# A change to a kernel

A Trainium2 kernel in raw Bass. Each change is traced through the code before it is run; then its result is given, and at the end why.

## The inputs

The reference program's inputs, by name, type and shape:

~~~text
x: float32 [2, 64, 1024]
ctx_4096: float32 [2, 1024, 1024]
L0_xattn_x1_scale: float32 [1]
L0_xattn_x1_zp: float32 [1]
L0_xattn_x2_scale: float32 [1]
L0_xattn_x2_zp: float32 [1]
L0_attn_wq: float32 [1024, 1024]
L0_attn_bq: float32 [1024]
L0_attn_wk: float32 [1024, 256]
L0_attn_bk: float32 [256]
L0_attn_wv: float32 [1024, 256]
L0_attn_bv: float32 [256]
L0_ffn_A: float32 [64, 16, 1024]
L0_ffn_B: float32 [64, 1024, 16]
L0_ffn_Wr: float32 [64, 1024]
L1_xattn_affine_w: float32 [16]
L1_xattn_affine_b: float32 [1]
L1_attn_Wq: float32 [1024, 1024]
L1_attn_Wk: float32 [1024, 256]
L1_attn_Wv: float32 [1024, 256]
L1_attn_Wo: float32 [1024, 1024]
L1_ffn_route_w: float32 [8, 1024]
L1_ffn_A: float32 [8, 16, 1024]
L1_ffn_Bw: float32 [8, 1024, 16]
~~~

## The kernel

This version passes the check below. Parts that the changes do not touch are left out, as marked.

~~~python
from contextlib import ExitStack
import numpy as np
import concourse.bass as bass
from concourse import mybir
F32 = mybir.dt.float32
BF16 = mybir.dt.bfloat16
U32 = mybir.dt.uint32
ALU = mybir.AluOpType
ACT = mybir.ActivationFunctionType
AX = mybir.AxisListType
P = 128
NB = 2
S = 64
D = 1024
KT = D // P
HALF = 512
H, KV, DH = 32, 8, 32
DKV = KV * DH
NPTS = 1024
NN = 16
TILES = NB * NPTS // P
PTP = 64
KROWS = 24
LO, HI = 128, 8
EXPERTS, RANK = 64, 16
EXP1 = 8
SCALING0 = 2.0
QMAX = 255.0
QMID = 128.0
MAGIC = 12582912.0
EPS = 1e-5
ATTN_SCALE = float(1.0 / np.sqrt(np.float32(DH)))
LOWEST = -3.0e38
ONEHOT_AT = {1: 2, 2: 3, 3: 4, 4: 5, 5: 6, 6: 7}
MASKED = -1.0e30
NORM_OF = (0, 1, 2, 4, 5)
C_ID, C_COS, C_SIN, C_MASK, C_IOTA, C_PCOL, C_SELJ, C_SELK = 0, 128, 160, 192, 256, 264, 265, 273
C_ALL = 289
def shape_constants():
# ... lines 40 to 45 left out
    c[:, C_COS:C_COS + DH] = np.tile(np.cos(ang), (1, 2))
# ... lines 47 to 56 left out
def build(nc, A, out):
    with ExitStack() as ctx:
        sems = {}
        def sem(name):
            if name not in sems:
                sems[name] = ctx.enter_context(nc.semaphore(name))
            return sems[name]
        def sb(name, shape, dt=F32):
            return ctx.enter_context(nc.sbuf_tensor(name, shape, dt))
        ring = sb("ring", [P, 4 * 2048])
        arc = sb("arc", [P, 8192])
        ard = sb("ard", [P, 8192])
        are = sb("are", [P, 12288])
# ... lines 70 to 91 left out
        lof = sb("lof", [P, P])
        loT = sb("loT", [P, P], BF16)
        rt = sb("rt", [P, 6 * EXPERTS])
        tbl = bufZ[:, 0:192].rearrange("p (t c) -> p t c", t=3)
        tpart = sb("tpart", [P, 3, 64], BF16)
        wsel = sb("wsel", [P, 24])
        veps = sb("veps", [P, 1])
        bperm = sb("bperm", [P, 2, HALF])
        onesr = bufY[0:1, 1536:1536 + P]
        xout = bufX[:, 0:D]
        ident = cst[:, C_ID:C_ID + P]
        cosb = cst[:, C_COS:C_COS + DH]
        sinb = cst[:, C_SIN:C_SIN + DH]
# ... lines 105 to 109 left out
        dist_ps = ctx.enter_context(nc.psum_tensor("dist_ps", [P, NPTS], F32))
        bank = [dist_ps[:, 0:HALF], dist_ps[:, HALF:NPTS]] + [
            ctx.enter_context(nc.psum_tensor(f"bank{i}", [P, HALF], F32))[:, :] for i in range(2, 8)]
        c2 = arc[:, :].bitcast(BF16).rearrange("p (b k n) -> p b k n", b=NB, k=KT)
        BT = arc[:, :].rearrange("p (c n) -> p c n", c=KT)
        Wo = arc[:, :].rearrange("p (k n) -> p k n", k=KT)
        AT = ard[:, :].rearrange("p (k n) -> p k n", k=KT)
        Wq1 = ard[:, :].rearrange("p (k n) -> p k n", k=KT)
        W0 = are[:, :].rearrange("p (k n) -> p k n", k=KT)
        Wkv1 = are[:, 8192:12288].rearrange("p (k n) -> p k n", k=KT)
        LOb = [are[:, 0:8192].bitcast(BF16), ring[:, :].bitcast(BF16)]
        a1raw = are[:, 8192:9216]
        b1raw = are[:, 9216:10240].rearrange("p (k i r) -> p k i r", k=EXP1, i=8)
        rwraw = are[0:EXP1, 10240:11264]
        wrraw = ard[0:EXPERTS, 0:1024]
        slot = [ring[:, 2048 * i:2048 * i + 2048] for i in range(4)]
# ... lines 126 to 129 left out
        kTt = bufZ[:, 1024:1280].rearrange("p (a m) -> p a m", a=2)
        PT = bufX[:, :].rearrange("p (r c m) -> p r c m", r=4, c=4)
        BT1 = knn_d[:, :]
        gcopy = [bufZ[:, 256 + HALF * i:256 + HALF * (i + 1)] for i in range(2)]
        masked = [bufX[:, HALF * i:HALF * (i + 1)] for i in range(4)]
        knn_L = knn_rows[0:KROWS, 0:NPTS].bitcast(BF16).rearrange("r (b n) -> r b n", b=NB)
        knn_R = knn_rows[0:KROWS, NPTS:2 * NPTS].bitcast(BF16).rearrange("r (b n) -> r b n", b=NB)
# ... lines 137 to 143 left out
        def layer_weights(l):
            if l == 0:
                return (lambda k, h: W0[:, k, h * HALF:(h + 1) * HALF], lambda k: W0[:, k, D:D + DKV],
                        lambda k: W0[:, k, D + DKV:D + 2 * DKV])
            return (lambda k, h: Wq1[:, k, h * HALF:(h + 1) * HALF], lambda k: Wkv1[:, k, 0:DKV],
                    lambda k: Wkv1[:, k, DKV:2 * DKV])
        ctx_v = A["ctx_4096"].rearrange("b (k p) n -> b p k n", p=P)
        out_v = out.rearrange("b s d -> (b s) d")
        xy_scratch = nc.dram_tensor("xy_scratch", (5, 2 * NB, NPTS), BF16, kind="Internal").ap()
        sq_scratch = nc.dram_tensor("sq_scratch", (3, NB, NPTS), BF16, kind="Internal").ap()
        lo_scratch = nc.dram_tensor("lo_scratch", (NB, P, P), BF16, kind="Internal").ap()
        block = ctx.enter_context(nc.Block())
        @block.sync
        def _(sp):
            def load(dst, src, name):
                sp.dma_start(dst, src).then_inc(sem(name), 16)
            for b in range(NB):
                load(pts[:, 0:2, b * NPTS // PTP:(b + 1) * NPTS // PTP],
                     A["ctx_4096"][b, 0:2, :].rearrange("c (p i) -> p c i", p=PTP), "ld_xy")
            def load_ctx(i):
                if i >= 4:
                    sp.wait_ge(sem("c2_ready"), i - 3)
                b, kp = i // 4, i % 4
                load(slot[i % 4].rearrange("p (k n) -> p k n", k=2), ctx_v[b, :, 2 * kp:2 * kp + 2, :], f"ld_ctx{i}")
            load_ctx(0)
            sp.wait_ge(sem("parts_ready"), 3)
            sp.dma_start(xy_scratch.rearrange("t r (p i) -> p (t r) i", p=PTP),
                         xyp.rearrange("p t c (b i) -> p (t c b) i", b=NB)).then_inc(sem("parts_out"), 16)
            sp.dma_start(sq_scratch.rearrange("t r (p i) -> p (t r) i", p=PTP),
                         sqp.rearrange("p t (b i) -> p (t b) i", b=NB)).then_inc(sem("parts_out"), 16)
            load_ctx(1)
            sp.wait_ge(sem("knn_rows_set"), 2)
            sp.wait_ge(sem("parts_out"), 32)
            xy = xy_scratch.rearrange("t (c b) n -> (t c) b n", c=2)
            for r in range(3):
# ... lines 179 to 187 left out
            for i in range(4):
                sp.wait_ge(sem("c2_ready"), 5 + i)
                load(slot[i].rearrange("p (c n) -> p c n", c=2),
                     A["L0_ffn_A"].rearrange("(c k) r d -> (k r) c d", c=KT)[:, 2 * i:2 * i + 2, :], f"ld_a{i}")
            for i in range(4):
                sp.wait_ge(sem("prep_filled"), 4 * i + 4)
                load(slot[i].rearrange("p (k n) -> p k n", k=16),
                     A["L0_ffn_B"].rearrange("k (p i) r -> p k (i r)", i=8)[:, 16 * i:16 * i + 16, :], f"ld_b{i}")
            sp.wait_ge(sem("qkv_done"), 1)
            load(a1raw, A["L1_ffn_A"].rearrange("e r d -> (e r) d"), "ld_f1")
            load(b1raw.rearrange("p k i r -> p k (i r)"), A["L1_ffn_Bw"].rearrange("k (p i) r -> p k (i r)", i=8), "ld_f1")
            load(rwraw, A["L1_ffn_route_w"], "ld_f1")
            sp.wait_ge(sem("h0_filled"), 2)
            load(Wq1, A["L1_attn_Wq"].rearrange("(k p) n -> p k n", p=P), "ld_wq")
            sp.wait_ge(sem("ffn0_filled"), 2)
            load(Wo, A["L1_attn_Wo"].rearrange("(k p) n -> p k n", p=P), "ld_wo")
            sp.wait_ge(sem("f1_filled"), 5)
            load(Wkv1[:, :, 0:DKV], A["L1_attn_Wk"].rearrange("(k p) n -> p k n", p=P), "ld_wk")
            load(Wkv1[:, :, DKV:2 * DKV], A["L1_attn_Wv"].rearrange("(k p) n -> p k n", p=P), "ld_wv")
            sp.wait_ge(sem("out_ready"), 2)
            sp.dma_start(out_v, xout).then_inc(sem("stored"), 16)
            sp.wait_ge(sem("stored"), 16)
        @block.tensor
        def _(pe):
            mm, tp = nc.tensor.matmul, nc.tensor.transpose
            def dist(t):
                b, u, n4 = t // 8, (t // 4) % 2, t % 4
                if t == 0:
                    pe.wait_ge(sem("ld_knn"), 8 * 16)
                if t:
                    pe.wait_ge(sem("dist_free"), t)
                q = knn_L[:, b, :].rearrange("r (u i n) -> r u n i", u=2, n=4)[:, u, n4, :]
                for h in range(2):
                    m = mm(bank[h][:, :], q, knn_R[:, b, h * HALF:(h + 1) * HALF], start=True, stop=True)
                m.then_inc(sem("dist_ready"), 1)
            def transpose_x(n):
                for h in range(2):
                    pe.wait_ge(sem("xn_ready"), 2 * NORM_OF[n] + h + 1)
                    for k in range(4 * h, 4 * h + 4):
                        m = tp(bank[2 + h][:, (k % 4) * P:(k % 4 + 1) * P], xn[:, k * P:(k + 1) * P], ident)
                    m.then_inc(sem("xnT_filled"), 1)
            def prep(g, bk):
                s, j = (g // 4) % 4, g % 4
                if g >= 16:
                    pe.wait_ge(sem("perm_ready"), g - 15)
                elif j == 0:
                    pe.wait_ge(sem(f"ld_a{s}"), 16)
                for q in range(4):
                    if g < 16:
                        k, c = 2 * j + q // 2, q % 2
                        src = slot[s][:, c * D + k * P:c * D + (k + 1) * P]
                    else:
                        src = bperm[:, g % 2, q * P:(q + 1) * P]
                    m = tp(bank[bk][:, q * P:(q + 1) * P], src, ident)
                m.then_inc(sem("prep_filled"), 1)
            def preps(first, n, banks):
                for i in range(n):
                    if i >= len(banks):
                        pe.wait_ge(sem("prep_evac"), first + i - len(banks) + 1)
                    prep(first + i, banks[i % len(banks)])
            def qkv(l, at):
# ... lines 249 to 262 left out
            def transpose_low(b):
                pe.wait_ge(sem("lo_ready"), b + 1)
                tp(bank[7][:, P:2 * P], lof[:, :], ident).then_inc(sem("loT_filled"), 1)
            def attention(l, at, prep_a, prep_b):
                qkv(l, at)
                if prep_a:
                    pe.wait_ge(sem("ld_wr"), 16)
                    for k in range(KT):
                        m = tp(bank[4][:, k * EXPERTS:(k + 1) * EXPERTS], wrraw[:, k * P:(k + 1) * P],
                               ident[0:EXPERTS, 0:EXPERTS])
                    m.then_inc(sem("wrT_filled"), 1)
                    dist(7)
                    preps(*prep_a)
                    pe.wait_ge(sem("prep_evac"), prep_a[0] + prep_a[1])
                pe.wait_ge(sem("rope_done"), 3 * (l + 1))
                for h in range(2):
                    for c in range(4):
                        m = tp(bank[2 + h][:, c * P:(c + 1) * P], bufX[:, (4 * h + c) * P:(4 * h + c + 1) * P], ident)
                    m.then_inc(sem("qT_filled"), 1)
                for a in range(2):
                    m = tp(bank[6][:, a * P:(a + 1) * P], bufX[:, D + a * P:D + (a + 1) * P], ident)
                m.then_inc(sem("kT_filled"), 1)
                pe.wait_ge(sem("qkT_ready"), 3 * (l + 1))
                def scores(r):
                    for a in range(2):
                        for j in range(4):
                            for b in range(NB):
                                m = mm(bank[2 + r][S * b:S * b + S, (4 * a + j) * S:(4 * a + j + 1) * S],
                                       qT[32 * r:32 * r + 32, 4 * a + j, S * b:S * b + S],
                                       kTt[32 * r:32 * r + 32, a, S * b:S * b + S], start=True, stop=True)
                    m.then_inc(sem("scores_filled"), 1)
                def probs_transposed(r):
                    pe.wait_ge(sem("probs_ready"), 4 * l + r + 1)
                    for c in range(4):
                        m = tp(bank[2 + r][:, c * P:(c + 1) * P], bufY[:, r * HALF + c * P:r * HALF + (c + 1) * P], ident)
                    m.then_inc(sem("PT_filled"), 1)
                for r in range(3):
                    scores(r)
                if l == 0:
                    scores(3)
                    dist(8)
                    pe.wait_ge(sem("v_ready"), 4)
                    preps(*prep_b)
                    dist(9)
                    probs_transposed(0)
                    pe.wait_ge(sem("prep_evac"), prep_b[0] + prep_b[1])
                else:
                    probs_transposed(0)
                    scores(3)
                pe.wait_ge(sem("v_ready"), 4 * (l + 1))
                for r in range(4):
                    if r < 3:
                        probs_transposed(r + 1)
                    pe.wait_ge(sem("PT_ready"), 4 * l + r + 1)
                    for c in range(4):
                        g = 4 * (c // 2) + r
                        o = (2 * g + c % 2) * DH
                        for dup in range(2):
                            for b in range(NB):
                                m = mm(bank[6 + dup][S * b:S * b + S, o:o + DH],
                                       PT[S * dup:S * dup + S, r, c, S * b:S * b + S],
                                       vsb[S * dup:S * dup + S, b, g * DH:(g + 1) * DH], start=True, stop=True)
                m.then_inc(sem("attn_filled"), 1)
# ... lines 326 to 354 left out
            for h in range(2):
                for k in range(KT):
                    if k == 2:
                        dist(11 + h)
                    m = mm(bank[4 + h][:, :], xnTk[:, k, :], AT[:, k, h * HALF:(h + 1) * HALF],
                           start=(k == 0), stop=(k == KT - 1))
                m.then_inc(sem("h0_filled"), 1)
            preps(24, 8, (2, 3))
            dist(13)
            pe.wait_ge(sem("prep_evac"), 32)
            pe.wait_ge(sem("hg_ready"), 2)
            for h in range(2):
# ... lines 367 to 369 left out
            pe.wait_ge(sem("hgT_ready"), 2)
            for h in range(2):
                for c in range(KT):
                    if c == 2:
                        dist(14 + h)
                    m = mm(bank[6 + h][:, :], xnTk[:, c, :], BT[:, c, h * HALF:(h + 1) * HALF],
                           start=(c == 0), stop=(c == KT - 1))
                m.then_inc(sem("ffn0_filled"), 1)
            pe.wait_ge(sem("ld_f1"), 48)
            for h in range(2):
                for k in range(4):
                    m = tp(bank[2 + h][:, k * P:(k + 1) * P], a1raw[:, (4 * h + k) * P:(4 * h + k + 1) * P], ident)
                m.then_inc(sem("f1_filled"), 1)
            for h in range(2):
                pe.wait_ge(sem("perm_ready"), 17 + h)
                for i in range(4):
                    m = tp(bank[4 + h][:, i * P:(i + 1) * P], bperm[:, h, i * P:(i + 1) * P], ident)
                m.then_inc(sem("f1_filled"), 1)
            pe.wait_ge(sem("xn_ready"), 8)
            pe.wait_ge(sem("wsel_ready"), 1)
# ... lines 390 to 392 left out
            for k in range(KT):
                m = tp(bank[7][:, k * EXP1:(k + 1) * EXP1], rwraw[:, k * P:(k + 1) * P], ident[0:EXP1, 0:EXP1])
            m.then_inc(sem("f1_filled"), 1)
            pe.wait_ge(sem("f1_evac"), 5)
            transpose_low(1)
            pe.wait_ge(sem("table_ready"), 1)
            for g in range(TILES):
                b = g // 8
                if g % 2 == 0:
                    pe.wait_ge(sem("onehot_ready"), g // 2 + 1)
                if g >= 4:
                    pe.wait_ge(sem("gather_copied") if g % 2 else sem("gather_masked"), g // 2 - 1)
                for kk in range(NN):
                    blk = (g % 8) * NN + kk
# ... lines 407 to 411 left out
            R = bufY[:, 0:D].rearrange("p (u j m) -> p u j m", u=2, j=4)
# ... lines 413 to 421 left out
            for h in range(2):
                for c in range(4):
                    m = tp(bank[2 + h][:, c * P:(c + 1) * P], xn[:, (4 * h + c) * P:(4 * h + c + 1) * P], ident)
                m.then_inc(sem("oT_filled"), 1)
            pe.wait_ge(sem("ld_wo"), 16)
            pe.wait_ge(sem("oT_ready"), 2)
            for h in range(2):
# ... lines 429 to 437 left out
            pe.wait_ge(sem("wh_ready"), 1)
            tp(bank[7][:, 0:P], xn[:, 0:P], ident).then_inc(sem("whT_filled"), 1)
            pe.wait_ge(sem("whT_ready"), 1)
            for h in range(2):
# ... lines 442 to 444 left out
        def _(act):
            cp = nc.scalar.copy
            def scale_ctx(i):
                act.wait_ge(sem(f"ld_ctx{i}"), 16)
                nc.scalar.activation(slot[i % 4], slot[i % 4], ACT.Relu, bias=z2, scale=r2)\
                    .then_inc(sem("ctx_scaled"), 1)
            def permute(g):
                if g < 16:
                    s, j = g // 4, g % 4
                    if j == 0:
                        act.wait_ge(sem(f"ld_b{s}"), 16)
                    src = slot[s].rearrange("p (c k i r) -> p c i k r", c=2, k=8, i=8)[:, j // 2, 4 * (j % 2):4 * (j % 2) + 4]
                else:
                    src = b1raw.rearrange("p k i r -> p i k r")[:, 4 * (g - 16):4 * (g - 16) + 4]
                if g >= 2:
                    act.wait_ge(sem("prep_filled"), 16 + g - 1)
                cp(bperm[:, g % 2, :].rearrange("p (i k r) -> p i k r", i=4, k=8), src).then_inc(sem("perm_ready"), 1)
            def evac_preps(first, n, banks):
                if first >= 16:
                    permute(first - 16)
                    permute(first - 15)
                for i in range(n):
                    g, bk = first + i, banks[i % len(banks)]
                    act.wait_ge(sem("prep_filled"), g + 1)
                    s, j = (g // 4) % 4, g % 4
                    if g < 16:
                        dst = AT[:, 2 * j:2 * j + 2, 256 * s:256 * s + 256]
                        src = bank[bk][:, :].rearrange("p (k n) -> p k n", k=2)
                    else:
                        dst = BT[:, 2 * s + j // 2, (j % 2) * HALF:(j % 2 + 1) * HALF]
                        src = bank[bk][:, :]
                    cp(dst, src).then_inc(sem("prep_evac"), 1)
                    if g >= 16 and i + 2 < n:
                        permute(g - 14)
            def attention(l, prep_a, prep_b):
                if prep_a:
                    act.wait_ge(sem("wrT_filled"), 1)
                    cp(wrT[:, :, :].rearrange("p k e -> p (k e)"), bank[4][:, :]).then_inc(sem("wrT_ready"), 1)
                    evac_preps(*prep_a)
                act.wait_ge(sem("qkv_done"), l + 1)
                for b in range(NB):
                    for dup in range(2):
                        cp(vsb[S * dup:S * dup + S, b, :], bank[7][S * b:S * b + S, 0:DKV]).then_inc(sem("v_ready"), 1)
                for h in range(2):
                    act.wait_ge(sem("qT_filled"), 2 * l + h + 1)
                    cp(bufZ[:, h * HALF:(h + 1) * HALF], bank[2 + h][:, :]).then_inc(sem("qkT_ready"), 1)
                act.wait_ge(sem("kT_filled"), l + 1)
                cp(bufZ[:, D:D + 2 * P], bank[6][:, 0:2 * P]).then_inc(sem("qkT_ready"), 1)
                def exponentials(r):
                    act.wait_ge(sem("scores_shifted"), 4 * l + r + 1)
                    p = bufY[:, r * HALF:(r + 1) * HALF]
                    nc.scalar.activation(p, p, ACT.Exp, scale=ATTN_SCALE).then_inc(sem("probs_ready"), 1)
                def evac_probs(r):
                    act.wait_ge(sem("PT_filled"), 4 * l + r + 1)
                    cp(bufX[:, r * HALF:(r + 1) * HALF], bank[2 + r][:, :]).then_inc(sem("PT_ready"), 1)
                exponentials(0)
                exponentials(1)
                if l == 0:
                    exponentials(2)
                    exponentials(3)
                    evac_preps(*prep_b)
                    for r in range(4):
                        evac_probs(r)
                else:
                    for r in range(2):
                        evac_probs(r)
                        exponentials(2 + r)
                    evac_probs(2)
                    evac_probs(3)
            def load(dst, src, name):
                act.dma_start(dst, src).then_inc(sem(name), 16)
            load(x[:, :], A["x"].rearrange("b s d -> (b s) d"), "ld_x")
            for i, n in enumerate(("L0_xattn_x1_scale", "L0_xattn_x1_zp", "L0_xattn_x2_scale", "L0_xattn_x2_zp")):
# ... lines 518 to 527 left out
            for h in range(2):
                act.wait_ge(sem("xnT_filled"), h + 1)
                for b in range(NB):
                    src = bank[2 + h][:, :].rearrange("p (k m) -> p k m", k=4)[:, :, S * b:S * b + S]
                    cp(c1T[:, 4 * h:4 * h + 4, b, S * b:S * b + S], src).then_inc(sem("xnT_ready"), 1)
            for i in range(2, 8):
                scale_ctx(i)
# ... lines 535 to 541 left out
            def evac_stage(n):
                for h in range(2):
                    act.wait_ge(sem("xnT_filled"), 2 * n + h + 1)
                    cp(xnT[:, h * HALF:(h + 1) * HALF], bank[2 + h][:, :]).then_inc(sem("xnT_ready"), 1)
            evac_stage(1)
            attention(0, (0, 8, (2, 3)), (8, 8, (6, 7)))
            evac_preps(16, 8, (2, 3, 4, 5))
            evac_stage(2)
            act.wait_ge(sem("loT_filled"), 1)
            cp(loT[:, :], bank[7][:, P:2 * P]).then_inc(sem("loT_ready"), 1)
            act.wait_ge(sem("route_top"), 1)
            nc.scalar.activation(rt[:, 256:320], rt[:, 0:64], ACT.Exp, bias=rstd[:, 2:3]).then_inc(sem("route_exp"), 1)
            evac_preps(24, 8, (2, 3))
            for h in range(2):
                act.wait_ge(sem("hgT_filled"), h + 1)
                cp(xnT[:, h * HALF:(h + 1) * HALF], bank[2 + h][:, :]).then_inc(sem("hgT_ready"), 1)
            act.wait_ge(sem("ld_f1"), 48)
            permute(16)
            permute(17)
            act.wait_ge(sem("dist_ready"), TILES)
            for h in range(2):
                act.wait_ge(sem("f1_filled"), h + 1)
                cp(w1T[:, 4 * h:4 * h + 4, EXP1:EXP1 + P], bank[2 + h][:, :].rearrange("p (k n) -> p k n", k=4))\
                    .then_inc(sem("f1_evac"), 1)
            act.wait_ge(sem("tile_done"), TILES)
            for h in range(2):
                act.wait_ge(sem("f1_filled"), h + 3)
                cp(BT1[:, h * HALF:(h + 1) * HALF], bank[4 + h][:, :]).then_inc(sem("f1_evac"), 1)
            act.wait_ge(sem("f1_filled"), 5)
            cp(w1T[:, :, 0:EXP1], bank[7][:, 0:KT * EXP1].rearrange("p (k n) -> p k n", k=KT)).then_inc(sem("f1_evac"), 1)
            act.wait_ge(sem("loT_filled"), 2)
            act.wait_ge(sem("flat_done"), 16)
            cp(loT[:, :], bank[7][:, P:2 * P]).then_inc(sem("loT_ready"), 1)
            for p in range(TILES // 2):
                act.wait_ge(sem("gather_filled"), 2 * p + 2)
                if p >= 2:
                    act.wait_ge(sem("pool_masked"), p - 1)
                cp(gcopy[p % 2], bank[3 + 2 * (p % 2)][:, :]).then_inc(sem("gather_copied"), 1)
            evac_stage(3)
            attention(1, None, None)
            for h in range(2):
                act.wait_ge(sem("oT_filled"), h + 1)
                cp(xnT[:, h * HALF:(h + 1) * HALF], bank[2 + h][:, :]).then_inc(sem("oT_ready"), 1)
            evac_stage(4)
            act.wait_ge(sem("whT_filled"), 1)
            cp(xnTk[:, 0, :], bank[7][:, 0:P]).then_inc(sem("whT_ready"), 1)
        @block.vector
        def _(dve):
            v = nc.vector
            chain = [0]
            def link(ins):
                chain[0] += 1
                ins.then_inc(sem("dve_chain"), 1)
                dve.wait_ge(sem("dve_chain"), chain[0])
            def statistics(h, view=None):
                return v.bn_stats(stats[:, h, :], x[:, h * HALF:(h + 1) * HALF] if view is None else view)
            def normalise(n, meanwhile=None):
                v.bn_aggr(mv[:, :], stats[:, :, :]).then_inc(sem("stats_ready"), 1)
                if meanwhile:
                    meanwhile()
                dve.wait_ge(sem("rstd_ready"), n + 1)
                for h in range(2):
                    c = slice(h * HALF, (h + 1) * HALF)
                    ins = v.tensor_scalar(xn[:, c], x[:, c], mv[:, 0:1], rstd[:, 0:1], ALU.subtract, ALU.mult)
                    if n:
                        ins.then_inc(sem("xn_ready"), 1)
                return ins
            def nearest(t):
                dve.wait_ge(sem("dist_ready"), t + 1)
                link(v.max(v8[:, 0, :], dist_ps[:, :]))
                v.max_index(idx[:, t, 0:8], v8[:, 0, :], dist_ps[:, :])
                v.match_replace(knn_d[:, :], v8[:, 0, :], dist_ps[:, :], LOWEST).then_inc(sem("dist_free"), 1)
            def next_nearest(t):
                dve.wait_ge(sem("dist_free"), t + 1)
                link(v.max(v8[:, 1, :], knn_d[:, :]))
                v.max_index(idx[:, t, 8:16], v8[:, 1, :], knn_d[:, :]).then_inc(sem("tile_done"), 1)
            def neighbours(t):
                nearest(t)
                next_nearest(t)
            def low_parts(b):
                ib = idx[:, 8 * b:8 * b + 8, :].rearrange("p t k -> p (t k)")
                dve.wait_ge(sem("tile_done"), 8 * (b + 1))
                if b:
                    dve.wait_ge(sem("loT_ready"), 1)
                link(v.tensor_scalar(lohi[:, :], ib, LO - 1, None, ALU.bitwise_and))
                v.tensor_copy(lof[:, :], lohi[:, :]).then_inc(sem("lo_ready"), 1)
                dve.wait_ge(sem("lo_ready"), b + 1)
            def high_parts(b):
                ib = idx[:, 8 * b:8 * b + 8, :].rearrange("p t k -> p (t k)")
                link(v.tensor_scalar(lohi[:, :], ib, 7, None, ALU.logical_shift_right))
                link(v.tensor_tensor(hioh[:, P * b:P * b + P, :], lohi[:, :].unsqueeze(2).to_broadcast([P, P, HI]),
                                     iota8.unsqueeze(1).to_broadcast([P, P, HI]), ALU.is_equal))
            def onehot(q):
                b, c = q // 4, q % 4
                dve.wait_ge(sem("lo_bcast"), q + 1)
                a = LOb[b][:, 4096 * c:4096 * c + 4096]
                v.tensor_scalar(a, a, pcol, None, ALU.is_equal).then_inc(sem("onehot_ready"), 1)
            def round_ctx(i):
                dve.wait_ge(sem("ctx_scaled"), i + 1)
                v.tensor_scalar(slot[i % 4], slot[i % 4], QMAX, MAGIC, ALU.min, ALU.add).then_inc(sem("ctx_rounded"), 1)
            def rope(src, lo, g):
                hd, nr = DH // 2, src.shape[1] // (g * DH)
                ps = src.rearrange("p (r j d) -> p r j d", j=g, d=DH)
                flat, prod = bufX[:, lo:lo + nr * g * DH], bufZ[:, lo:lo + nr * g * DH]
                dst = flat.rearrange("p (j r d) -> p r j d", j=g, d=DH)
                a = prod.rearrange("p (j r d) -> p r j d", j=g, d=DH)
                def table(t, w):
                    return t.unsqueeze(1).unsqueeze(1).to_broadcast([P, nr, g, w])
                v.tensor_tensor(a, ps, table(cosb, DH), ALU.mult)
                v.tensor_tensor(dst[:, :, :, 0:hd], ps[:, :, :, hd:DH], table(sinb[:, 0:hd], hd), ALU.mult)
                link(v.tensor_tensor(dst[:, :, :, hd:DH], ps[:, :, :, 0:hd], table(sinb[:, hd:DH], hd), ALU.mult))
                v.tensor_tensor(flat, flat, prod, ALU.add).then_inc(sem("rope_done"), 1)
            def attention(l, mid, late):
                for h in range(2):
                    dve.wait_ge(sem("q_filled"), 2 * l + h + 1)
                    rope(bank[4 + h], h * HALF, 4)
                    for t in mid[h]:
                        neighbours(t)
                dve.wait_ge(sem("k_filled"), l + 1)
                rope(bank[6][:, 0:DKV], D, 1)
                for t in mid[2]:
                    neighbours(t)
                smv = smx[:, :].rearrange("p (a r j) -> p r a j", a=2, r=4)
                sdv = sden[:, :].rearrange("p (a r j) -> p r a j", a=2, r=4)
                for r in range(4):
                    dve.wait_ge(sem("scores_filled"), 4 * l + r + 1)
                    ps = bank[2 + r][:, :].rearrange("p (c m) -> p c m", c=8)
                    pd = bufY[:, r * HALF:(r + 1) * HALF].rearrange("p (c m) -> p c m", c=8)
                    mx = rt[:, 8 * r:8 * r + 8]
                    if l:
                        link(v.tensor_tensor(pd, ps, maskb.unsqueeze(1).to_broadcast([P, 8, S]), ALU.add))
                        ps = pd
                    link(v.tensor_reduce(mx, ps, AX.X, ALU.max))
                    v.tensor_tensor(pd, ps, mx.unsqueeze(2).to_broadcast([P, 8, S]), ALU.subtract)\
                        .then_inc(sem("scores_shifted"), 1)
                if late:
                    neighbours(late[0])
                    low_parts(0)
                    high_parts(0)
                for r in range(4):
                    dve.wait_ge(sem("probs_ready"), 4 * l + r + 1)
                    ins = v.tensor_reduce(sdv[:, r], bufY[:, r * HALF:(r + 1) * HALF].rearrange("p (a j m) -> p a j m", a=2, j=4),
                                          AX.X, ALU.add)
                link(ins)
                link(v.reciprocal(smx[:, :], sden[:, :]))
                for t in late[1:]:
                    neighbours(t)
                dve.wait_ge(sem("attn_filled"), l + 1)
                rd = smx[:, :].rearrange("p (g u) -> p g u", u=2)
                ov = xn[:, :].rearrange("p (g u d) -> p g u d", g=16, u=2)
                for u in range(2):
                    ins = v.tensor_tensor(ov[:, :, u, :], bank[6 + u][:, :].rearrange("p (g d) -> p g d", g=16),
                                          rd[:, :, u].unsqueeze(2).to_broadcast([P, 16, DH]), ALU.mult)
                return ins
            def add_to_x(first, last=False):
                ins = v.tensor_tensor(x[:, :], x[:, :], first, ALU.add)
                link(ins)
# ... lines 699 to 709 left out
            def quantiser():
                dve.wait_ge(sem("ld_scal"), 64)
                v.reciprocal(sc2[:, 0:1], s1).then_inc(sem("scal_ready"), 1)
                v.reciprocal(sc2[:, 1:2], s2).then_inc(sem("scal_ready"), 1)
                v.tensor_scalar(sc2[:, 2:3], z1, -1.0, QMID, ALU.mult, ALU.add).then_inc(sem("scal_ready"), 1)
                v.tensor_scalar(sc2[:, 3:4], z2, -1.0, QMID, ALU.mult, ALU.add).then_inc(sem("scal_ready"), 1)
                v.tensor_tensor(sc2[:, 4:5], s1, s2, ALU.mult).then_inc(sem("scal_ready"), 1)
                dve.wait_ge(sem("scal_ready"), 5)
# ... lines 718 to 779 left out
            for h in range(2):
# ... lines 781 to 783 left out
                v.tensor_tensor(xn[:, h * HALF:(h + 1) * HALF].rearrange("p (e r) -> p e r", r=RANK),
                                bank[4 + h][:, :].rearrange("p (e r) -> p e r", r=RANK),
                                G[:, 32 * h:32 * h + 32].unsqueeze(2).to_broadcast([P, 32, RANK]), ALU.mult)\
                    .then_inc(sem("hg_ready"), 1)
                neighbours(12 + h)
            neighbours(14)
            for h in range(2):
                dve.wait_ge(sem("ffn0_filled"), h + 1)
                xv = x[:, :].rearrange("p (q i) -> p i q", i=8)[:, 4 * h:4 * h + 4, :]
                ins = v.scalar_tensor_tensor(out=xv, in0=bank[6 + h][:, :].rearrange("p (i q) -> p i q", i=4),
                                             scalar=sc2[:, 11:12], in1=xv, op0=ALU.mult, op1=ALU.add)
                link(ins)
                ins = statistics(h, xv)
                if h == 0:
                    neighbours(15)
            link(ins)
            normalise(3)
            low_parts(1)
            dve.wait_ge(sem("table_filled"), 1)
            link(v.tensor_copy(tbl[:, 0, :].rearrange("p (m h) -> p m h", m=8),
                               bank[6][:, 0:64].rearrange("p (h m) -> p m h", m=8)))
            link(v.tensor_copy(tpart[:, 0, :], tbl[:, 0, :]))
            link(v.tensor_tensor(tbl[:, 1, :], tbl[:, 0, :], tpart[:, 0, :], ALU.subtract))
            link(v.tensor_copy(tpart[:, 1, :], tbl[:, 1, :]))
            link(v.tensor_tensor(tbl[:, 2, :], tbl[:, 1, :], tpart[:, 1, :], ALU.subtract))
            v.tensor_copy(tpart[:, 2, :], tbl[:, 2, :]).then_inc(sem("table_ready"), 1)
            onehot(0)
            onehot(1)
            high_parts(1)
            R = bufY[:, 0:D].rearrange("p (u j b m) -> p u b j m", u=2, j=4, b=NB)
            def fold(g):
                b, u, n4 = g // 8, (g // 4) % 2, g % 4
                v.tensor_reduce(R[:, u, b, :, n4 * NN:(n4 + 1) * NN].rearrange("p j k -> p k j"),
                                masked[2 * (g % 2) + g // 2 % 2].rearrange("p (k j h) -> p k j h", k=NN, j=4),
                                AX.X, ALU.add).then_inc(sem("gather_done"), 1)
# ... lines 819 to 858 left out
            v.tensor_tensor(xn[:, 0:P].rearrange("p (e r) -> p e r", r=RANK),
                            bank[6][:, EXP1:EXP1 + P].rearrange("p (e r) -> p e r", r=RANK),
                            rt[:, 16:24].unsqueeze(2).to_broadcast([P, EXP1, RANK]), ALU.mult).then_inc(sem("wh_ready"), 1)
            xo = xout.rearrange("p (q i) -> p i q", i=8)
            for h in range(2):
# ... lines 864 to 868 left out
        def _(pool):
# ... lines 870 to 875 left out
            def power(n):
                pool.wait_ge(sem("stats_ready"), n + 1)
                g.tensor_scalar(veps[:, :], mv[:, 1:2], EPS, None, ALU.add).then_inc(sem("veps_ready"), 1)
                pool.wait_ge(sem("veps_ready"), n + 1)
                g.tensor_tensor(rstd[:, 0:1], veps[:, :], rstd[:, 1:2], ALU.pow).then_inc(sem("rstd_ready"), 1)
            def low_row(b):
                pool.wait_ge(sem("loT_ready"), b + 1)
                pool.wait_ge(sem("qkv_done"), 1) if b == 0 else pool.wait_ge(sem("prep_filled"), 32)
                g.dma_start(lo_scratch[b], loT[:, :]).then_inc(sem("flat_done"), 16)
                pool.wait_ge(sem("flat_done"), 16 * (b + 1))
                g.dma_start(LOb[b][0:1, :], lo_scratch[b].rearrange("p n -> (p n)").unsqueeze(0)).then_inc(sem("row_done"), 16)
            def broadcast_low(q):
                b, c = q // 4, q % 4
                pool.wait_ge(sem("row_done"), 16 * (b + 1))
                a = LOb[b][:, 4096 * c:4096 * c + 4096]
                g.partition_broadcast(a, a[0:1, :], P).then_inc(sem("lo_bcast"), 1)
            power(0)
            for i in range(8):
                pool.wait_ge(sem("ctx_rounded"), i + 1)
                b, kp = i // 4, i % 4
                g.tensor_scalar(c2[:, b, 2 * kp:2 * kp + 2, :].rearrange("p k n -> p (k n)"), slot[i % 4], 1.0,
                                -(MAGIC + QMID), ALU.mult, ALU.add).then_inc(sem("c2_ready"), 1)
            power(1)
            power(2)
            low_row(0)
            for q in range(4):
                broadcast_low(q)
            power(3)
            low_row(1)
            for p in range(TILES // 2):
                gr = 2 * p + 1
                pool.wait_ge(sem("gather_copied"), p + 1)
                if p >= 2:
                    pool.wait_ge(sem("gather_done"), 2 * p - 2)
                g.tensor_tensor(masked[2 + p % 2].rearrange("p (k j h) -> p k j h", k=NN, j=4),
                                gcopy[p % 2].rearrange("p (k j h) -> p k j h", k=NN, j=4),
# ... lines 912 to 917 left out
_INS = ["x", "ctx_4096", "L0_xattn_x1_scale", "L0_xattn_x1_zp", "L0_xattn_x2_scale", "L0_xattn_x2_zp",
# ... lines 919 to 921 left out
def kernel(**inputs):
# ... lines 923 to 926 left out
    for name in _INS + ["consts"]:
        a = shape_constants() if name == "consts" else np.ascontiguousarray(inputs[name])
        arrays[f"in_{name}"] = a
        args[name] = nc.dram_tensor(f"in_{name}", a.shape, mybir.dt.from_np(a.dtype), kind="ExternalInput").ap()
    out = nc.dram_tensor("out", (NB, S, D), F32, kind="ExternalOutput").ap()
# ... lines 932 to 935 left out
~~~

## The check

Each version is built for the chip and then run in the instruction-level simulator with its race detector on. The run must end, and the outputs must be finite and agree with the reference within bounds. A version can fail by a data race, a semaphore race, a deadlock, NaN or inf, wrong values, a read of memory that it has not written, or a refusal by the build. The simulator fills memory that was never written with NaN and refuses most reads of bytes that still belong to an earlier tile.

## Change 1, to the kernel above

~~~diff
--- before.py
+++ after.py
@@ -96,7 +96,7 @@
         tpart = sb("tpart", [P, 3, 64], BF16)
         wsel = sb("wsel", [P, 24])
         veps = sb("veps", [P, 1])
-        bperm = sb("bperm", [P, 2, HALF])
+        bperm = sb("bperm", [P, 2 * HALF])
         onesr = bufY[0:1, 1536:1536 + P]
         xout = bufX[:, 0:D]
         ident = cst[:, C_ID:C_ID + P]
@@ -130,6 +130,7 @@
         kTt = bufZ[:, 1024:1280].rearrange("p (a m) -> p a m", a=2)
         PT = bufX[:, :].rearrange("p (r c m) -> p r c m", r=4, c=4)
         BT1 = knn_d[:, :]
+        permuted = [(are if u < 4 else ring)[:, 1024 * (u % 4):1024 * (u % 4) + 1024] for u in range(8)] + [bperm[:, :]]
         gcopy = [bufZ[:, 256 + HALF * i:256 + HALF * (i + 1)] for i in range(2)]
         masked = [bufX[:, HALF * i:HALF * (i + 1)] for i in range(4)]
         knn_L = knn_rows[0:KROWS, 0:NPTS].bitcast(BF16).rearrange("r (b n) -> r b n", b=NB)
@@ -197,13 +198,21 @@
             load(a1raw, A["L1_ffn_A"].rearrange("e r d -> (e r) d"), "ld_f1")
             load(b1raw.rearrange("p k i r -> p k (i r)"), A["L1_ffn_Bw"].rearrange("k (p i) r -> p k (i r)", i=8), "ld_f1")
             load(rwraw, A["L1_ffn_route_w"], "ld_f1")
+            def low_row(b):
+                sp.wait_ge(sem("loT_ready"), b + 1)
+                sp.dma_start(lo_scratch[b], loT[:, :]).then_inc(sem("flat_done"), 16)
+                sp.wait_ge(sem("flat_done"), 16 * (b + 1))
+                sp.wait_ge(sem("prep_filled"), 24 + 8 * b)
+                load(LOb[b][0:1, :], lo_scratch[b].rearrange("p n -> (p n)").unsqueeze(0), f"row_done{b}")
+            low_row(0)
             sp.wait_ge(sem("h0_filled"), 2)
             load(Wq1, A["L1_attn_Wq"].rearrange("(k p) n -> p k n", p=P), "ld_wq")
-            sp.wait_ge(sem("ffn0_filled"), 2)
-            load(Wo, A["L1_attn_Wo"].rearrange("(k p) n -> p k n", p=P), "ld_wo")
+            low_row(1)
             sp.wait_ge(sem("f1_filled"), 5)
             load(Wkv1[:, :, 0:DKV], A["L1_attn_Wk"].rearrange("(k p) n -> p k n", p=P), "ld_wk")
             load(Wkv1[:, :, DKV:2 * DKV], A["L1_attn_Wv"].rearrange("(k p) n -> p k n", p=P), "ld_wv")
+            sp.wait_ge(sem("ffn0_filled"), 2)
+            load(Wo, A["L1_attn_Wo"].rearrange("(k p) n -> p k n", p=P), "ld_wo")
             sp.wait_ge(sem("out_ready"), 2)
             sp.dma_start(out_v, xout).then_inc(sem("stored"), 16)
             sp.wait_ge(sem("stored"), 16)
@@ -229,7 +238,7 @@
             def prep(g, bk):
                 s, j = (g // 4) % 4, g % 4
                 if g >= 16:
-                    pe.wait_ge(sem("perm_ready"), g - 15)
+                    pe.wait_ge(sem("perm_ready"), (g - 16) // 2 + 1)
                 elif j == 0:
                     pe.wait_ge(sem(f"ld_a{s}"), 16)
                 for q in range(4):
@@ -237,7 +246,8 @@
                         k, c = 2 * j + q // 2, q % 2
                         src = slot[s][:, c * D + k * P:c * D + (k + 1) * P]
                     else:
-                        src = bperm[:, g % 2, q * P:(q + 1) * P]
+                        o = (g % 2) * HALF + q * P
+                        src = permuted[(g - 16) // 2][:, o:o + P]
                     m = tp(bank[bk][:, q * P:(q + 1) * P], src, ident)
                 m.then_inc(sem("prep_filled"), 1)
             def preps(first, n, banks):
@@ -359,8 +369,9 @@
                     m = mm(bank[4 + h][:, :], xnTk[:, k, :], AT[:, k, h * HALF:(h + 1) * HALF],
                            start=(k == 0), stop=(k == KT - 1))
                 m.then_inc(sem("h0_filled"), 1)
+            dist(13)
             preps(24, 8, (2, 3))
-            dist(13)
+            dist(14)
             pe.wait_ge(sem("prep_evac"), 32)
             pe.wait_ge(sem("hg_ready"), 2)
             for h in range(2):
@@ -370,20 +381,22 @@
             pe.wait_ge(sem("hgT_ready"), 2)
             for h in range(2):
                 for c in range(KT):
-                    if c == 2:
-                        dist(14 + h)
+                    if h == 0 and c == 3:
+                        dist(15)
                     m = mm(bank[6 + h][:, :], xnTk[:, c, :], BT[:, c, h * HALF:(h + 1) * HALF],
                            start=(c == 0), stop=(c == KT - 1))
                 m.then_inc(sem("ffn0_filled"), 1)
+            pe.wait_ge(sem("lo_ready"), 2)
+            tp(bank[0][:, P:2 * P], lof[:, :], ident).then_inc(sem("loT_filled"), 1)
             pe.wait_ge(sem("ld_f1"), 48)
             for h in range(2):
                 for k in range(4):
                     m = tp(bank[2 + h][:, k * P:(k + 1) * P], a1raw[:, (4 * h + k) * P:(4 * h + k + 1) * P], ident)
                 m.then_inc(sem("f1_filled"), 1)
             for h in range(2):
-                pe.wait_ge(sem("perm_ready"), 17 + h)
+                pe.wait_ge(sem("perm_ready"), 9)
                 for i in range(4):
-                    m = tp(bank[4 + h][:, i * P:(i + 1) * P], bperm[:, h, i * P:(i + 1) * P], ident)
+                    m = tp(bank[4 + h][:, i * P:(i + 1) * P], permuted[8][:, (4 * h + i) * P:(4 * h + i + 1) * P], ident)
                 m.then_inc(sem("f1_filled"), 1)
             pe.wait_ge(sem("xn_ready"), 8)
             pe.wait_ge(sem("wsel_ready"), 1)
@@ -394,7 +407,6 @@
                 m = tp(bank[7][:, k * EXP1:(k + 1) * EXP1], rwraw[:, k * P:(k + 1) * P], ident[0:EXP1, 0:EXP1])
             m.then_inc(sem("f1_filled"), 1)
             pe.wait_ge(sem("f1_evac"), 5)
-            transpose_low(1)
             pe.wait_ge(sem("table_ready"), 1)
             for g in range(TILES):
                 b = g // 8
@@ -448,21 +460,15 @@
                 act.wait_ge(sem(f"ld_ctx{i}"), 16)
                 nc.scalar.activation(slot[i % 4], slot[i % 4], ACT.Relu, bias=z2, scale=r2)\
                     .then_inc(sem("ctx_scaled"), 1)
-            def permute(g):
-                if g < 16:
-                    s, j = g // 4, g % 4
-                    if j == 0:
-                        act.wait_ge(sem(f"ld_b{s}"), 16)
-                    src = slot[s].rearrange("p (c k i r) -> p c i k r", c=2, k=8, i=8)[:, j // 2, 4 * (j % 2):4 * (j % 2) + 4]
+            def permute(u):
+                if u < 8:
+                    if u % 2 == 0:
+                        act.wait_ge(sem(f"ld_b{u // 2}"), 16)
+                    src = slot[u // 2][:, 1024 * (u % 2):1024 * (u % 2) + 1024].rearrange("p (k i r) -> p i k r", k=8, i=8)
                 else:
-                    src = b1raw.rearrange("p k i r -> p i k r")[:, 4 * (g - 16):4 * (g - 16) + 4]
-                if g >= 2:
-                    act.wait_ge(sem("prep_filled"), 16 + g - 1)
-                cp(bperm[:, g % 2, :].rearrange("p (i k r) -> p i k r", i=4, k=8), src).then_inc(sem("perm_ready"), 1)
+                    src = b1raw.rearrange("p k i r -> p i k r")
+                cp(permuted[u].rearrange("p (i k r) -> p i k r", i=8, k=8), src).then_inc(sem("perm_ready"), 1)
             def evac_preps(first, n, banks):
-                if first >= 16:
-                    permute(first - 16)
-                    permute(first - 15)
                 for i in range(n):
                     g, bk = first + i, banks[i % len(banks)]
                     act.wait_ge(sem("prep_filled"), g + 1)
@@ -474,8 +480,6 @@
                         dst = BT[:, 2 * s + j // 2, (j % 2) * HALF:(j % 2 + 1) * HALF]
                         src = bank[bk][:, :]
                     cp(dst, src).then_inc(sem("prep_evac"), 1)
-                    if g >= 16 and i + 2 < n:
-                        permute(g - 14)
             def attention(l, prep_a, prep_b):
                 if prep_a:
                     act.wait_ge(sem("wrT_filled"), 1)
@@ -545,19 +549,25 @@
                     cp(xnT[:, h * HALF:(h + 1) * HALF], bank[2 + h][:, :]).then_inc(sem("xnT_ready"), 1)
             evac_stage(1)
             attention(0, (0, 8, (2, 3)), (8, 8, (6, 7)))
+            for u in range(4):
+                permute(u)
             evac_preps(16, 8, (2, 3, 4, 5))
             evac_stage(2)
             act.wait_ge(sem("loT_filled"), 1)
             cp(loT[:, :], bank[7][:, P:2 * P]).then_inc(sem("loT_ready"), 1)
             act.wait_ge(sem("route_top"), 1)
             nc.scalar.activation(rt[:, 256:320], rt[:, 0:64], ACT.Exp, bias=rstd[:, 2:3]).then_inc(sem("route_exp"), 1)
+            for u in range(4, 8):
+                permute(u)
             evac_preps(24, 8, (2, 3))
             for h in range(2):
                 act.wait_ge(sem("hgT_filled"), h + 1)
                 cp(xnT[:, h * HALF:(h + 1) * HALF], bank[2 + h][:, :]).then_inc(sem("hgT_ready"), 1)
             act.wait_ge(sem("ld_f1"), 48)
-            permute(16)
-            permute(17)
+            permute(8)
+            act.wait_ge(sem("loT_filled"), 2)
+            act.wait_ge(sem("flat_done"), 16)
+            cp(loT[:, :], bank[0][:, P:2 * P]).then_inc(sem("loT_ready"), 1)
             act.wait_ge(sem("dist_ready"), TILES)
             for h in range(2):
                 act.wait_ge(sem("f1_filled"), h + 1)
@@ -569,9 +579,6 @@
                 cp(BT1[:, h * HALF:(h + 1) * HALF], bank[4 + h][:, :]).then_inc(sem("f1_evac"), 1)
             act.wait_ge(sem("f1_filled"), 5)
             cp(w1T[:, :, 0:EXP1], bank[7][:, 0:KT * EXP1].rearrange("p (k n) -> p k n", k=KT)).then_inc(sem("f1_evac"), 1)
-            act.wait_ge(sem("loT_filled"), 2)
-            act.wait_ge(sem("flat_done"), 16)
-            cp(loT[:, :], bank[7][:, P:2 * P]).then_inc(sem("loT_ready"), 1)
             for p in range(TILES // 2):
                 act.wait_ge(sem("gather_filled"), 2 * p + 2)
                 if p >= 2:
@@ -787,6 +794,8 @@
                     .then_inc(sem("hg_ready"), 1)
                 neighbours(12 + h)
             neighbours(14)
+            neighbours(15)
+            low_parts(1)
             for h in range(2):
                 dve.wait_ge(sem("ffn0_filled"), h + 1)
                 xv = x[:, :].rearrange("p (q i) -> p i q", i=8)[:, 4 * h:4 * h + 4, :]
@@ -795,10 +804,10 @@
                 link(ins)
                 ins = statistics(h, xv)
                 if h == 0:
-                    neighbours(15)
+                    onehot(0)
+                    high_parts(1)
             link(ins)
             normalise(3)
-            low_parts(1)
             dve.wait_ge(sem("table_filled"), 1)
             link(v.tensor_copy(tbl[:, 0, :].rearrange("p (m h) -> p m h", m=8),
                                bank[6][:, 0:64].rearrange("p (h m) -> p m h", m=8)))
@@ -807,9 +816,7 @@
             link(v.tensor_copy(tpart[:, 1, :], tbl[:, 1, :]))
             link(v.tensor_tensor(tbl[:, 2, :], tbl[:, 1, :], tpart[:, 1, :], ALU.subtract))
             v.tensor_copy(tpart[:, 2, :], tbl[:, 2, :]).then_inc(sem("table_ready"), 1)
-            onehot(0)
             onehot(1)
-            high_parts(1)
             R = bufY[:, 0:D].rearrange("p (u j b m) -> p u b j m", u=2, j=4, b=NB)
             def fold(g):
                 b, u, n4 = g // 8, (g // 4) % 2, g % 4
@@ -878,15 +885,9 @@
                 g.tensor_scalar(veps[:, :], mv[:, 1:2], EPS, None, ALU.add).then_inc(sem("veps_ready"), 1)
                 pool.wait_ge(sem("veps_ready"), n + 1)
                 g.tensor_tensor(rstd[:, 0:1], veps[:, :], rstd[:, 1:2], ALU.pow).then_inc(sem("rstd_ready"), 1)
-            def low_row(b):
-                pool.wait_ge(sem("loT_ready"), b + 1)
-                pool.wait_ge(sem("qkv_done"), 1) if b == 0 else pool.wait_ge(sem("prep_filled"), 32)
-                g.dma_start(lo_scratch[b], loT[:, :]).then_inc(sem("flat_done"), 16)
-                pool.wait_ge(sem("flat_done"), 16 * (b + 1))
-                g.dma_start(LOb[b][0:1, :], lo_scratch[b].rearrange("p n -> (p n)").unsqueeze(0)).then_inc(sem("row_done"), 16)
             def broadcast_low(q):
                 b, c = q // 4, q % 4
-                pool.wait_ge(sem("row_done"), 16 * (b + 1))
+                pool.wait_ge(sem(f"row_done{b}"), 16)
                 a = LOb[b][:, 4096 * c:4096 * c + 4096]
                 g.partition_broadcast(a, a[0:1, :], P).then_inc(sem("lo_bcast"), 1)
             power(0)
@@ -897,11 +898,9 @@
                                 -(MAGIC + QMID), ALU.mult, ALU.add).then_inc(sem("c2_ready"), 1)
             power(1)
             power(2)
-            low_row(0)
             for q in range(4):
                 broadcast_low(q)
             power(3)
-            low_row(1)
             for p in range(TILES // 2):
                 gr = 2 * p + 1
                 pool.wait_ge(sem("gather_copied"), p + 1)
~~~

### Trace

1. The hunks in order.
- `bperm` becomes [P, 1024], with the same bytes.
- New list `permuted`: units 0-3 in `are[:, 0:4096]`, 4-7 in `ring[:, 0:4096]`, 8 in `bperm`.
- SP gains `low_row(0)` and `low_row(1)` with `row_done0`/`row_done1`; the Wo load moves behind Wk/Wv.
- PE `prep` waits `perm_ready` per pair and reads `permuted`.
- PE: `dist(13)` before `preps(24)`, `dist(14)` after it, `dist(15)` at h=0, c=3 of ffn0; low transpose 1 goes to `bank[0]` behind ffn0; f1 waits `perm_ready` 9.
- ACT `permute(u)` handles 1024 columns, in batches 0-3, 4-7 and 8; the second `loT` copy moves up.
- DVE: `neighbours(15)` and `low_parts(1)` move before the ffn0 wait, `onehot(0)` and `high_parts(1)` between its halves.
- Pool loses both `low_row` calls.

2. Is the permuted data the same? Before, g = 4s+j took unit c = j//2 of slot s, half j%2 of i. Now u = 2s+c reads `slot[u // 2][:, 1024 * (u % 2):...]` as (k i r) with 8·8·16 = 1024 and writes it as (i k r). `prep(g)` reads `permuted[(g - 16) // 2]` at `(g % 2) * HALF + q * P`, which is i = 4(g%2)+q. At g=16 that is unit 0, i 0-3; g=21 is unit 2, i 4-7; g=31 is unit 7, i 4-7. For unit 8, f1 uses `(4 * h + i) * P`. The matching holds.

3. Counts of `perm_ready`: g=16 waits 1, g=23 waits 4, g=24 waits 5, g=31 waits 8, f1 waits 9. ACT issues permute 0..8 in that order, so each count names the right copy. `ld_b0`..`ld_b3` are waited at u = 0, 2, 4, 6, covering both units of each slot.

4. What does permute 0-3 overwrite in `are`? W0, read by `qkv`. ACT has passed `act.wait_ge(sem("qkv_done"), l + 1)` within `attention(0)`. The printed views over that range are W0 and LOb[0]; the body of qkv is left out, but SP already overwrites part of W0 (`a1raw`) on the same `qkv_done`. Closed by that wait.

5. Does permute 4-7 destroy unread data in ring columns 0:4096? Those are slots 0 and 1, B experts for units 0-3. Their only readers are permutes 0-3, earlier on ACT. Between the batches ACT waits `prep_filled` up to 24, and PE reached that only after `perm_ready` 4, so the reads have finished. Units 4-7 come from slots 2 and 3, columns 4096:8192, disjoint from the destination.

6. `low_row(0)` on SP. `loT_ready` 1 is ACT's first copy. The DMA to `lo_scratch[0]` is waited to 16 before the read back, which the Trainium skill requires since one queue does not order dependent DMAs. The row write covers `are` partition 0, columns 0:8192, after `prep_filled` 24, so PE has read units 0-3 (g 16..23). W0 is covered by SP's earlier `qkv_done` wait. Pool's broadcasts wait `row_done0` 16 and inherit this. Can different increments meet `flat_done` 16? The second DMA issues only after `loT_ready` 2, which ACT raises after its own wait for `flat_done` 16; no.

7. `low_row(1)`: `prep_filled` 24+8 = 32, so units 4-7 and slots 2-3 have been read; the row then covers all of ring, partition 0. ACT's rewrite of `loT` waits `flat_done` 16, so the first DMA has finished reading. Sources and destinations are both BF16, so moving from Pool to SP demands no cast, which the Trainium skill reserves to the GpSimd queue.

8. Can the SP order hang? SP blocks in `low_row(0)` until ACT passes evac_preps(16) and evac_stage(2); `ld_b` and `ld_f1` were issued before that. Then `h0_filled` 2, Wq. `low_row(1)` needs `loT_ready` 2: ACT needs `ld_f1`, `loT_filled` 2; PE needs `lo_ready` 2 and ffn0. None needs Wk, Wv or Wo. The Wk/Wv loads wait `f1_filled` 5, and PE's fifth f1 step needs no row 1. Wo over arc still waits `ffn0_filled` 2. The b1raw read by permute(8) is finished before Wk/Wv, through `perm_ready` 9 and `f1_filled` 5.

9. `dist(13)` before `preps(24)`: does it wait on something PE now delays? It needs `dist_free` 13, the match_replace of tile 12, which DVE does after hg half 0. That needs h0 and the gate. ACT issues `route_exp` before permute 4-7 and evac_preps(24). In the passing order, `preps(24)` already stalled on `prep_evac` 25, thus on ACT passing `loT_filled` 1 and `route_top`; what these need from PE therefore precedes `preps(24)`, and only h0 stands between, printed. Lines 781-783 are left out; hg half 0 consumes `bank[4]` and G. No printed edge closes a cycle.

10. The remaining tiles. `dist(14)` needs tile 13 reduced: neighbours(13) follows hg half 1, with dist(13) issued. `dist(15)` at c=3 needs tile 14 reduced, done by neighbours(14). DVE then waits `dist_ready` 16, which PE gives inside ffn0 h=0 once `hgT_ready` 2 arrives from ACT; ACT needs only hg and evac. Does the interruption damage the group open in `bank[6]`? `dist` writes banks 0 and 1, and the Trainium skill limits a first matmul's clearing to the bank it writes; closed.

11. `bank[0]` transpose: `pe.wait_ge(sem("lo_ready"), 2)`. DVE raises it in low_parts(1), after waiting `tile_done` 16 and the `dist_free` 16 in next_nearest(15). All reads of `dist_ps` have ended, so neither a WAR race nor a bank collision with VectorE remains. The second `lof` write waits `loT_ready` 1, so PE has read the first. ACT reads `bank[0][:, P:2 * P]` after `loT_filled` 2. A later writer of bank 0 in left-out lines would follow the gathers, whose tiles 8-15 need onehot of batch 1, itself behind `loT_ready` 2.

12. PE waits `lo_ready` 2 before f1: does DVE need PE first? DVE reaches low_parts(1) before `dve.wait_ge(sem("ffn0_filled"), h + 1)`. ACT's permute(8) precedes its wait for `loT_filled` 2, so PE's `perm_ready` 9 is met. Then `f1_filled` is served in the old order, and `f1_evac` 5 is still counted.

13. DVE: `onehot(0)` waits `lo_bcast` 1. Pool is past power(2), with `row_done0` from step 6, and power(3) still follows the four broadcasts, as normalise(3) needs. high_parts(1) overwrites `lohi` after `lo_ready` 2 was waited, and writes only rows P:2P of `hioh`; its allocation is left out. The links in high_parts, together with `link(ins)`, complete both statistics before bn_aggr. `onehot_ready` still counts q = 0, 1 in order.

14. Legality: copies on ACT keep a partition plus three free dims; `permuted[8]` has a writer (permute(8)) before f1; `row_done0/1` adds one semaphore; no SBUF growth.

15. Weighing: no fault found. The riskiest new access is permute 4-7 writing ring under slots 0 and 1, closed by `prep_filled` 24 behind `perm_ready` 4; next is the `bank[0]` transpose, closed by `lo_ready` 2. Residual doubt lies in left-out aliases and lines 781-783. The forecast is a pass.

Verdict before the run: it passes the check (chance of passing: 86 in 100).

### Result

The version passed the check.

## Why change 1 passed

A near version failed with a semaphore race:

~~~text
SemaphoreRace: SP (I-114) increments semaphore 131:row_done from 16 to 32 and is not ordered after Pool (I-2603)'s wait for it >= 16, which can be met by SP (I-107) (incremented it to 16) and also by this update: on hardware the wait may pass after either.
~~~

From that version to this one:

~~~diff
--- before.py
+++ after.py
@@ -204,11 +204,10 @@
                 sp.wait_ge(sem("flat_done"), 16 * (b + 1))
                 sp.wait_ge(sem("prep_filled"), 24 + 8 * b)
-                load(LOb[b][0:1, :], lo_scratch[b].rearrange("p n -> (p n)").unsqueeze(0), "row_done")
+                load(LOb[b][0:1, :], lo_scratch[b].rearrange("p n -> (p n)").unsqueeze(0), f"row_done{b}")
             low_row(0)
             sp.wait_ge(sem("h0_filled"), 2)
             load(Wq1, A["L1_attn_Wq"].rearrange("(k p) n -> p k n", p=P), "ld_wq")
             low_row(1)
-            sp.wait_ge(sem("f1_filled"), 3)
-            sp.wait_ge(sem("perm_ready"), 9)
+            sp.wait_ge(sem("f1_filled"), 5)
             load(Wkv1[:, :, 0:DKV], A["L1_attn_Wk"].rearrange("(k p) n -> p k n", p=P), "ld_wk")
             load(Wkv1[:, :, DKV:2 * DKV], A["L1_attn_Wv"].rearrange("(k p) n -> p k n", p=P), "ld_wv")
@@ -889,5 +888,5 @@
             def broadcast_low(q):
                 b, c = q // 4, q % 4
-                pool.wait_ge(sem("row_done"), 16 * (b + 1))
+                pool.wait_ge(sem(f"row_done{b}"), 16)
                 a = LOb[b][:, 4096 * c:4096 * c + 4096]
                 g.partition_broadcast(a, a[0:1, :], P).then_inc(sem("lo_bcast"), 1)
~~~

The easiest break was the completion of the two row loads. In the kernel before the change one semaphore, `row_done`, served both, because Pool issued `low_row(1)` after its own four `broadcast_low` calls for b=0. Program order put the second increment after every wait for 16.

The change moves `low_row` to SP. SP reaches `low_row(1)` through `loT_ready` 2, which comes from `low_parts(1)`, the transpose and ACT's copy. On DVE `low_parts(1)` stands before `onehot(0)`, so nothing in that chain needs Pool to have passed a b=0 wait, nor row 0 to have landed.

The near version kept `"row_done"` for both loads. The message names SP I-107 (to 16) and I-114 (16 to 32). Only the two row loads increment `row_done`, so these are the row 0 and row 1 loads. Pool I-2603's wait for 16 stands before one of the b=0 broadcasts, since b=1 waits for 32. This version names them `f"row_done{b}"`, so each semaphore gets one DMA, and `pool.wait_ge(sem(f"row_done{b}"), 16)` can be met by that load alone. The other differing lines, the waits before the Wk/Wv loads, do not touch `row_done` and are not what the message reports; `f1_filled` 5 also covers PE's reads of `rwraw`, which Wk and Wv overwrite and which `f1_filled` 3 with `perm_ready` 9 did not cover.

The deciding rule, that an increment ordered neither after a wait nor after the increments the wait counted may not also meet it, is the one behind the message. The Trainium skill's DMA page agrees: two DMAs in flight sharing one semaphore can fill the count early. The run passes; the chip was not run.

The trace in hindsight. Step 6 came nearest to the deciding point: it proved `flat_done` safe through ACT's wait for 16, but for the row semaphores said only that the broadcasts "inherit this", and step 14 merely counted "one semaphore". Why two names are needed was never argued.

Step 11 rested on left-out gather lines for later writers of `bank[0]`. For the gathers the printed code closes it: ACT copies `bank[0]` before its five `f1_evac` increments, and PE waits for 5 before they start. Steps 4, 9 and 13 also leaned on left-out lines (qkv, lines 781-783, the size of `hioh`). The pass settles those doubts for the simulator only.

To carry over. When DMAs that share a completion semaphore move to another queue, check whether the later issue is still ordered after every wait on the earlier count, or after the completion of the earlier DMA; if program order on the old engine supplied that, a semaphore per transfer removes the ambiguity.
